# A change to a kernel

A Trainium2 kernel in raw Bass. Each change is traced through the code before it is run; then its result is given, and at the end why.

## The inputs

From the reference program:

~~~python
kernel_name = 'mk_seq_postln_d2_jaxref_r8_6058c7'
~~~

The reference program's inputs, by name, type and shape:

~~~text
L0_attn_resid: float32 [2, 2048, 128]
L0_attn_norm_w: float32 [128]
L0_attn_skip_w: float32 [256, 128]
L0_attn_in_w: float32 [256, 128]
L0_attn_conv_w: float32 [256, 1, 4]
L0_attn_conv_b: float32 [256]
L0_attn_Wd1: float32 [64, 256]
L0_attn_Wd2_w: float32 [256, 64]
L0_attn_Wd2_b: float32 [256]
L0_attn_WB: float32 [16, 256]
L0_attn_WC: float32 [16, 256]
L0_attn_A_log: float32 [256, 16]
L0_attn_W_D: float32 [256]
L0_attn_out_w: float32 [128, 256]
L0_ffn_weight: float32 [128, 128]
L0_ffn_bias: float32 [128]
L0_ffn_delta_w: float32 [128, 4]
L0_ffn_delta_act: float32 [1]
L1_attn_ln_gamma: float32 [128]
L1_attn_ln_beta: float32 [128]
L1_attn_Wq: float32 [128, 1024]
L1_attn_Wk: float32 [128, 1024]
L1_attn_Wv: float32 [128, 1024]
L1_attn_Wo: float32 [1024, 128]
L1_ffn_router_w: float32 [128, 8]
L1_ffn_router_b: float32 [8]
L1_ffn_sw1: float32 [128, 256]
L1_ffn_sb1: float32 [256]
L1_ffn_sw2: float32 [256, 128]
L1_ffn_sb2: float32 [128]
L1_ffn_rw1: float32 [8, 128, 256]
L1_ffn_rb1: float32 [8, 256]
L1_ffn_rw2: float32 [8, 256, 128]
L1_ffn_rb2: float32 [8, 128]
~~~

## The kernel

This version passes the check below. Parts that the changes do not touch are left out, as marked.

~~~python
from contextlib import ExitStack
import numpy as np
import concourse.bass as bass
from concourse import mybir
F32 = mybir.dt.float32
F32R = mybir.dt.float32r
BF16 = mybir.dt.bfloat16
U32 = mybir.dt.uint32
ALU = mybir.AluOpType
ACT = mybir.ActivationFunctionType
X_AXIS = mybir.AxisListType.X
P = 128
BANK = 512
BATCH, SEQ, D = 2, 2048, 128
TILES = SEQ // P
CHUNKS = SEQ // BANK
TPC = BANK // P
E, N, DDELTA, TAPS = 256, 16, 64, 4
EH = E // P
# ... lines 20 to 25 stand in the diff
PAIRS = HEADS // 2
EXPERTS, HID = 8, 256
HH = HID // P
EPS = 1e-5
EXP_LN = "natural_log_exp_and_others"
LN2 = float(np.log(2.0))
ROUND = float(1.5 * 2 ** 23)
def spread(ap, *dims):
    out = ap
    for _ in dims:
        out = out.unsqueeze(len(out.shape))
    return out.to_broadcast(list(ap.shape) + list(dims))
def sem_range(sems):
    return range(min(s.num for s in sems), max(s.num for s in sems) + 1)
class Phase:
    def __init__(self, nc):
        self.nc, self.ctx, self.sems = nc, ExitStack(), []
    def __enter__(self):
        self.ctx.__enter__()
        return self
    def __exit__(self, *a):
        return self.ctx.__exit__(*a)
    def sbuf(self, name, shape, dt=F32):
        return self.ctx.enter_context(self.nc.sbuf_tensor(name, shape, dt))
    def sem(self, name):
        s = self.ctx.enter_context(self.nc.semaphore(name))
        self.sems.append(s)
        return s
class Steps:
    def __init__(self, engine, sem):
        self.engine, self.sem, self.n = engine, sem, 0
    def mark(self, ins):
        self.n += 1
        ins.then_inc(self.sem, 1)
    def wait(self):
        self.engine.wait_ge(self.sem, self.n)
    def link(self, ins):
        self.mark(ins)
        self.wait()
def layer_norm_dve(nc, dve, st, x, tiles, tmp, stat, centred, squared, var_ready, rstd_rough, turn):
    mean, ss, y, t = (stat[:, i, 0:tiles] for i in range(4))
    st.link(nc.vector.reduce_sum(mean, x, X_AXIS))
    st.link(nc.vector.tensor_scalar(mean, mean, 1.0 / D, None, ALU.mult))
    nc.vector.tensor_tensor(x, x, spread(mean, D), ALU.subtract).then_inc(centred, 1)
    dve.wait_ge(squared, turn)
    st.link(nc.vector.reduce_sum(ss, tmp, X_AXIS))
    nc.vector.tensor_scalar(ss, ss, 1.0 / D, EPS, ALU.mult, ALU.add).then_inc(var_ready, 1)
    dve.wait_ge(rstd_rough, turn)
    newton(nc, st, y, ss, t)
    st.link(nc.vector.tensor_tensor(x, x, spread(y, D), ALU.mult))
def newton(nc, st, y, v, t):
    st.link(nc.vector.tensor_tensor(t, y, y, ALU.mult))
    st.link(nc.vector.tensor_tensor(t, t, v, ALU.mult))
    st.link(nc.vector.tensor_scalar(t, t, -0.5, 1.5, ALU.mult, ALU.add))
    st.link(nc.vector.tensor_tensor(y, y, t, ALU.mult))
def layer_norm_act(nc, act, st, x, tiles, tmp, stat, centred, squared, var_ready, rstd_rough, turn):
    ss, y = stat[:, 1, 0:tiles], stat[:, 2, 0:tiles]
    act.wait_ge(centred, turn)
    nc.scalar.activation(tmp, x, ACT.Square).then_inc(squared, 1)
    act.wait_ge(var_ready, turn)
    st.link(nc.scalar.activation(y, ss, ACT.Ln))
    nc.scalar.activation(y, y, ACT.Exp, scale=-0.5).then_inc(rstd_rough, 1)
def fp4_quantise(nc, st, x, blocks, amax, pow2, scale, gain, xs, pw, q, width=QBLOCK):
    st.link(nc.vector.tensor_reduce(amax, x, X_AXIS, ALU.max, apply_absolute_value=True))
    st.link(nc.vector.tensor_scalar(pow2, amax, 1e-30, None, ALU.max))
    st.link(nc.vector.tensor_scalar(pow2.bitcast(U32), pow2.bitcast(U32), 0x7F800000, None, ALU.bitwise_and))
    st.link(nc.vector.tensor_scalar(amax, amax, 0.0, None, ALU.is_equal))
    st.link(nc.vector.scalar_tensor_tensor(pow2, pow2, 0.25, amax, ALU.mult, ALU.add))
    st.link(nc.vector.tensor_tensor(scale, pow2, gain, ALU.mult))
    st.link(nc.vector.reciprocal(amax, scale))
    st.link(nc.vector.tensor_tensor(xs, x, spread(amax, width), ALU.mult))
    st.link(nc.vector.tensor_scalar(xs, xs, 6.0, -6.0, ALU.min, ALU.max))
    st.link(nc.vector.tensor_scalar(pw.bitcast(U32), xs.bitcast(U32), 0x7F800000, None, ALU.bitwise_and))
    st.link(nc.vector.tensor_scalar(pw, pw, 1.0, 4.0, ALU.max, ALU.min))
    st.link(nc.vector.scalar_tensor_tensor(xs, pw, 0.5 * ROUND, xs, ALU.mult, ALU.add))
    st.link(nc.vector.scalar_tensor_tensor(q, pw, -0.5 * ROUND, xs, ALU.mult, ALU.add))
def build(nc, ins, out):
    x_mid = [nc.dram_tensor(f"x_mid_{i}", (BATCH, SEQ, D), F32, kind="Internal").ap() for i in range(2)]
    with Phase(nc) as ph:
        ident = ph.sbuf("ident", [P, P])
        ident_bf = ph.sbuf("ident_bf", [P, P], BF16)
        ones = ph.sbuf("ones", [P, P])
        psum = ph.ctx.enter_context(nc.psum_tensor("psum", [P, 8 * BANK], F32))
# ... lines 109 to 130 left out
def phase1(nc, ins, x_out, ident, ident_bf, ones, psum):
    with Phase(nc) as ph:
# ... lines 133 to 142 left out
        w_d = ph.sbuf("w_d", [P, EH])
        decay = ph.sbuf("decay", [P, EH, N])
        pick = ph.sbuf("pick", [64, 2 * N, P], F32R)
# ... lines 146 to 156 left out
        with Phase(nc) as su, nc.Block() as block:
            pick_f = su.sbuf("pick_f", [64, 2 * N, P])
# ... lines 159 to 161 left out
            loads = [
# ... lines 163 to 168 left out
                (w_d[:], ins["W_D"]),
# ... lines 170 to 175 left out
            ] + [(bcd_wT[:, :, (2 * r + j) * N:(2 * r + j + 1) * N], ins[w].rearrange("(h p) n -> p h n", p=P))
                 for r in range(2) for j, w in enumerate(("WBT", "WCT"))]
            @block.sync
            def _(sp):
                for dst, src in loads:
                    sp.dma_start(dst, src).then_inc(weights, 16)
                sp.wait_ge(weights, 16 * len(loads))
            @block.gpsimd
            def _(pool):
                nc.gpsimd.memset(pick_f[:], 0.0).then_inc(memset, 1)
                pool.wait_ge(memset, 1)
                for r in range(2):
                    nc.gpsimd.affine_select(out=pick_f[:], in_=pick_f[:], compare_op=ALU.not_equal, fill=1.0,
                                            base=-2 * N * r, pattern=[[-1, 2 * N], [0, P]],
# ... lines 190 to 200 left out
            def _(dve):
                st = Steps(dve, step)
                dve.wait_ge(picked, 2)
                st.link(nc.vector.tensor_copy(pick[:], pick_f[:]))
                dve.wait_ge(act_done, 5)
                st.link(nc.vector.tensor_scalar(decay[:], decay[:], -1.0, None, ALU.mult))
                for k in range(TAPS):
                    st.link(nc.vector.tensor_tensor(tap_wT[:, k, :], in_wT[:], conv_rows[:, k, :], ALU.mult))
# ... lines 209 to 212 left out
                st.link(nc.vector.tensor_scalar(wq_small[:, 2, :], wq_small[:, 2, :], gain_act[:, 0:1], None, ALU.mult))
                nc.vector.tensor_tensor(view[0], blocks, spread(wq_small[:, 2, :], QBLOCK),
                                        ALU.mult).then_inc(w_quantised, 1)
# ... lines 216 to 230 left out
        xcT = ph.sbuf("xcT", [P, EH, SEQ])
        gate = ph.sbuf("gate", [P, EH, SEQ])
        delta = ph.sbuf("delta", [P, EH, SEQ])
        dx = ph.sbuf("dx", [P, EH, SEQ])
        bc = ph.sbuf("bc", [64, SEQ], F32R)
        carry = ph.sbuf("carry", [P, N, EH])
# ... lines 237 to 240 left out
def mixer_inputs(nc, ph, ins, b, m):
    resid, work, xnT, xcT, gate, delta, dx, bc = (m[k] for k in "resid work xnT xcT gate delta dx bc".split())
    tap_wT, skip_wT, bcd_wT, d2_wT = (m[k] for k in "tap_wT skip_wT bcd_wT d2_wT".split())
    conv_b, d2_b, norm_w, stat, psum, ident = (m[k] for k in "conv_b d2_b norm_w stat psum ident".split())
    with Phase(nc) as su, nc.Block() as block:
# ... lines 246 to 257 left out
        def _(dve):
# ... lines 259 to 262 left out
            st.link(nc.vector.tensor_tensor(work[:], resid[:], resid[:], ALU.mult))
            st.link(nc.vector.reduce_sum(ss, work[:], X_AXIS))
            nc.vector.tensor_scalar(ss, ss, 1.0 / D, EPS, ALU.mult, ALU.add).then_inc(var_ready, 1)
            dve.wait_ge(rstd_rough, 1)
            newton(nc, st, y, ss, t)
            nc.vector.tensor_tensor(work[:], resid[:], spread(y, D), ALU.mult).then_inc(normed, 1)
            for c in range(CHUNKS):
                dve.wait_ge(turned, c + 1)
                nc.vector.tensor_scalar(xnT[:, TAPS - 1 + c * BANK:TAPS - 1 + (c + 1) * BANK], banks(psum, c),
                                        norm_w[:, 0:1], None, ALU.mult).then_inc(xn_ready, 1)
            for c in range(CHUNKS):
                cols = slice(c * BANK, (c + 1) * BANK)
                dve.wait_ge(bcd_psum, c + 1)
                st.link(nc.vector.tensor_copy(bc[:, cols], banks(psum, 4 + c, parts=64)))
                nc.vector.tensor_tensor(bc[32:64, cols], psum[32:64, (4 + c) * BANK:(5 + c) * BANK],
                                        bc[32:64, cols].bitcast(F32), ALU.subtract).then_inc(bc_done, 1)
            for h in range(EH):
                for c in range(CHUNKS):
                    i = h * CHUNKS + c
                    dve.wait_ge(d2_psum, i + 1)
                    nc.vector.tensor_scalar(delta[:, h, c * BANK:(c + 1) * BANK], banks(psum, i % 4), d2_b[:, h:h + 1],
                                            0.0, ALU.add, ALU.max).then_inc(pos_done, 1)
            dve.wait_ge(soft, 1)
            dve.wait_ge(pos_done, EH * CHUNKS)
            st.link(nc.vector.tensor_tensor(delta[:], delta[:], big[:], ALU.add))
            st.link(nc.vector.tensor_tensor(dx[:], delta[:], xcT[:], ALU.mult))
        @block.scalar
        def _(act):
# ... lines 291 to 293 left out
            st.link(nc.scalar.activation(y, ss, ACT.Ln))
            nc.scalar.activation(y, y, ACT.Exp, scale=-0.5).then_inc(rstd_rough, 1)
            for dst, ready, done in ((xcT, conv_psum, conv_done), (gate, skip_psum, skip_done)):
                for h in range(EH):
                    for c in range(CHUNKS):
                        i = h * CHUNKS + c
                        act.wait_ge(ready, i + 1)
                        bias = conv_b[:, h:h + 1] if dst is xcT else 0.0
                        nc.scalar.activation(dst[:, h, c * BANK:(c + 1) * BANK], banks(psum, 4 * (dst is gate) + i % 4),
                                             ACT.Silu, bias=bias).then_inc(done, 1)
            for c in range(CHUNKS):
                act.wait_ge(bcd_psum, c + 1)
                nc.scalar.copy(delta_hid[64:P, c * BANK:(c + 1) * BANK],
                               psum[64:P, (4 + c) * BANK:(5 + c) * BANK]).then_inc(hid_done, 1)
            for h in range(EH):
                for c in range(CHUNKS):
                    i = h * CHUNKS + c
                    act.wait_ge(pos_done, i + 1)
                    nc.scalar.activation(big[:, h, c * BANK:(c + 1) * BANK], banks(psum, i % 4), ACT.Abs,
                                         bias=d2_b[:, h:h + 1]).then_inc(abs_done, 1)
            act.wait_ge(abs_done, EH * CHUNKS)
            st.link(nc.scalar.activation(big[:], big[:], ACT.Exp, scale=-1.0))
            nc.scalar.activation(big[:], big[:], ACT.Ln, bias=1.0).then_inc(soft, 1)
        @block.tensor
        def _(pe):
            pe.wait_ge(normed, 1)
            for c in range(CHUNKS):
                for j in range(TPC):
                    last = nc.tensor.transpose(psum[:, c * BANK + j * P:c * BANK + (j + 1) * P], work[:, c * TPC + j, :], ident[:])
                last.then_inc(turned, 1)
            pe.wait_ge(xn_ready, CHUNKS + 1)
            for h in range(EH):
                for c in range(CHUNKS):
                    i = h * CHUNKS + c
                    if i >= 4:
                        pe.wait_ge(conv_done, i - 3)
                    for k in range(TAPS):
                        last = nc.tensor.matmul(banks(psum, i % 4), tap_wT[:, k, h * P:(h + 1) * P],
                                                xnT[:, c * BANK + k:c * BANK + k + BANK], start=(k == 0), stop=(k == TAPS - 1))
                    last.then_inc(conv_psum, 1)
            for h in range(EH):
                for c in range(CHUNKS):
                    i = h * CHUNKS + c
                    if i >= 4:
                        pe.wait_ge(skip_done, i - 3)
                    nc.tensor.matmul(banks(psum, 4 + i % 4), skip_wT[:, h * P:(h + 1) * P],
                                     xnT[:, TAPS - 1 + c * BANK:TAPS - 1 + (c + 1) * BANK],
                                     start=True, stop=True).then_inc(skip_psum, 1)
            for c in range(CHUNKS):
                pe.wait_ge(conv_done, EH * CHUNKS)
                pe.wait_ge(skip_done, EH * CHUNKS)
                for h in range(EH):
                    last = nc.tensor.matmul(banks(psum, 4 + c), bcd_wT[:, h, :], xcT[:, h, c * BANK:(c + 1) * BANK],
                                            start=(h == 0), stop=(h == EH - 1))
                last.then_inc(bcd_psum, 1)
            for h in range(EH):
                for c in range(CHUNKS):
                    i = h * CHUNKS + c
                    pe.wait_ge(hid_done, c + 1)
                    if i >= 4:
                        pe.wait_ge(abs_done, i - 3)
                    nc.tensor.matmul(banks(psum, i % 4), d2_wT[64:P, h * P:(h + 1) * P],
                                     delta_hid[64:P, c * BANK:(c + 1) * BANK],
                                     start=True, stop=True).then_inc(d2_psum, 1)
    nc.all_engine_barrier(sems_to_clear=sem_range(su.sems))
def mixer_scan(nc, m):
    xcT, gate, delta, dx, bc, carry, decay, w_d, pick, psum, ident = (
        m[k] for k in "xcT gate delta dx bc carry decay w_d pick psum ident".split())
    b_rep = psum[:, 0:SCAN]
    c_rep = psum[:, SCAN:2 * SCAN]
    y_sum = psum[:, 2 * SCAN:4 * SCAN].rearrange("p (h s) -> p h s", h=EH)
    with Phase(nc) as su:
        c_sb = su.sbuf("c_sb", [P, SLOTS, SCAN])
        a_bar = su.sbuf("a_bar", [P, SLOTS, EH, SCAN])
        fed = su.sbuf("fed", [P, SLOTS, EH, SCAN])
        state = su.sbuf("state", [P, SLOTS, EH, SCAN])
        seen = su.sbuf("seen", [P, SLOTS, EH, SCAN])
        b_psum, c_psum, c_copied, a_ready, fed_ready, scanned, carried, seen_ready, summed, y_read, step = (
            su.sem(s) for s in "b_psum c_psum c_copied a_ready fed_ready scanned carried seen_ready summed y_read step".split())
        items = [(s, n) for s in range(SCANS) for n in range(N)]
# ... lines 374 to 389 stand in the diff
                    if n == 0 and s:
                        pe.wait_ge(y_read, s)
                    for h in range(EH):
                        for k in range(SCAN // BANK):
                            last = nc.tensor.matmul(y_sum[:, h, k * BANK:(k + 1) * BANK], ident[:],
# ... lines 395 to 405 stand in the diff
                    cols = slice(s * SCAN, (s + 1) * SCAN)
                    if i >= SLOTS:
                        act.wait_ge(scanned, i - SLOTS + 1)
                    for h in range(EH):
                        nc.scalar.activation(a_bar[:, i % SLOTS, h, :], delta[:, h, cols], ACT.Exp,
                                             scale=decay[:, h, n:n + 1]).then_inc(a_ready, 1)
                    act.wait_ge(c_psum, i + 1)
                    if i >= SLOTS:
                        act.wait_ge(seen_ready, i - SLOTS + 1)
                    nc.scalar.copy(c_sb[:, i % SLOTS, :], c_rep).then_inc(c_copied, 1)
            @block.vector
            def _(dve):
                st = Steps(dve, step)
                def feed(i):
                    s, n = items[i]
# ... lines 421 to 432 stand in the diff
                        dve.wait_ge(seen_ready, i - SLOTS + 1)
                        dve.wait_ge(carried, i - SLOTS + 1)
                    if s:
                        dve.wait_ge(carried, i - N + 1)
                    for h in range(EH):
                        last = nc.vector.tensor_tensor_scan(state[:, i % SLOTS, h, :], a_bar[:, i % SLOTS, h, :],
                                                            fed[:, i % SLOTS, h, :],
                                                            carry[:, n, h:h + 1] if s else 0.0, ALU.mult, ALU.add)
                        if h < EH - 1:
                            st.mark(last)
                    last.then_inc(scanned, 1)
# ... lines 444 to 457 stand in the diff
                    pool.wait_ge(scanned, i + 1)
                    pool.wait_ge(c_copied, i + 1)
                    if i >= SLOTS:
                        pool.wait_ge(summed, i - SLOTS + 1)
                    nc.gpsimd.tensor_tensor(seen[:, i % SLOTS], state[:, i % SLOTS],
                                            c_sb[:, i % SLOTS, :].unsqueeze(1).to_broadcast([P, EH, SCAN]),
                                            ALU.mult).then_inc(seen_ready, 1)
        nc.all_engine_barrier(sems_to_clear=sem_range(su.sems))
def mixer_output(nc, x_out, b, m):
    resid, work, dx, out_wT, stat, gain_act, ffn_parts, ffn_bias, psum, ident_bf = (
        m[k] for k in "resid work dx out_wT stat gain_act ffn_parts ffn_bias psum ident_bf".split())
    with Phase(nc) as su:
        pw = su.sbuf("pw", [P, TILES, D])
        q = su.sbuf("q", [P, TILES, D])
        qx = su.sbuf("qx", [P, TILES, D], BF16)
        qxT = su.sbuf("qxT", [P, SEQ], BF16)
        small = su.sbuf("small", [P, 3, TILES * NQ])
        projected, step, act_step, centred, squared, var_ready, rstd_rough = (
            su.sem(s) for s in "projected step act_step centred squared var_ready rstd_rough".split())
        quantised, turned, turned_sb, multiplied, stored = (su.sem(s) for s in "quantised turned turned_sb multiplied stored".split())
        norm = (centred, squared, var_ready, rstd_rough)
        with nc.Block() as block:
            @block.tensor
            def _(pe):
                for t in range(TILES):
                    for h in range(EH):
                        last = nc.tensor.matmul(psum[:, t * P:(t + 1) * P], dx[:, h, t * P:(t + 1) * P], out_wT[:, h, :],
                                                start=(h == 0), stop=(h == EH - 1))
                    last.then_inc(projected, 1)
                pe.wait_ge(quantised, 1)
                for c in range(CHUNKS):
                    turn = psum[:, (4 + c) * BANK:(4 + c) * BANK + BANK // 2].bitcast(BF16)
                    for j in range(TPC):
                        last = nc.tensor.transpose(turn[:, j * P:(j + 1) * P], qx[:, c * TPC + j, :], ident_bf[:])
                    last.then_inc(turned, 1)
                for t in range(TILES):
                    pe.wait_ge(turned_sb, t // TPC + 1)
                    for k in range(3):
                        last = nc.tensor.matmul(psum[:, t * P:(t + 1) * P], qxT[:, t * P:(t + 1) * P], ffn_parts[:, k, :],
                                                start=(k == 0), stop=(k == 2))
                    last.then_inc(multiplied, 1)
            @block.vector
            def _(dve):
                st = Steps(dve, step)
                flat = lambda ap: ap.rearrange("p t d -> p (t d)")
                for c in range(CHUNKS):
                    dve.wait_ge(projected, TPC * (c + 1))
                    cols = slice(c * BANK, (c + 1) * BANK)
                    st.link(nc.vector.scalar_tensor_tensor(flat(resid[:])[:, cols], flat(resid[:])[:, cols], 2.0,
                                                           banks(psum, c), ALU.mult, ALU.add))
                layer_norm_dve(nc, dve, st, resid[:], TILES, work[:], stat, *norm, 1)
                cut = lambda ap: ap.rearrange("p t (g w) -> p (t g) w", w=QBLOCK)
                fp4_quantise(nc, st, cut(resid[:]), TILES * NQ, small[:, 0, :], small[:, 1, :], small[:, 2, :],
                             gain_act[:, 0:1].to_broadcast([P, TILES * NQ]), cut(work[:]), cut(pw[:]), cut(q[:]))
                nc.vector.tensor_tensor(cut(qx[:]), cut(q[:]), spread(small[:, 1, :], QBLOCK),
                                        ALU.mult).then_inc(quantised, 1)
                st.link(nc.vector.tensor_tensor(resid[:], resid[:], ffn_bias[:].unsqueeze(1).to_broadcast([P, TILES, D]), ALU.add))
                for c in range(CHUNKS):
                    dve.wait_ge(turned, c + 1)
                    nc.vector.tensor_copy(qxT[:, c * BANK:(c + 1) * BANK],
                                          psum[:, (4 + c) * BANK:(4 + c) * BANK + BANK // 2].bitcast(BF16)).then_inc(turned_sb, 1)
                for c in range(CHUNKS):
                    dve.wait_ge(multiplied, TPC * (c + 1))
                    cols = slice(c * BANK, (c + 1) * BANK)
                    st.link(nc.vector.tensor_tensor(flat(resid[:])[:, cols], flat(resid[:])[:, cols], banks(psum, c), ALU.add))
                layer_norm_dve(nc, dve, st, resid[:], TILES, work[:], stat, *norm, 2)
            @block.scalar
            def _(act):
                st = Steps(act, act_step)
                for turn in (1, 2):
                    layer_norm_act(nc, act, st, resid[:], TILES, work[:], stat, *norm, turn)
        with nc.Block() as block:
            @block.sync
            def _(sp):
                for c in range(CHUNKS):
                    sp.dma_start(tokens(x_out, b, c), resid[:, c * TPC:(c + 1) * TPC, :]).then_inc(stored, 16)
                sp.wait_ge(stored, 16 * CHUNKS)
        nc.all_engine_barrier(sems_to_clear=sem_range(su.sems))
def phase2(nc, ins, x_in, x_out, ident, ident_bf, ones, psum):
    with Phase(nc) as ph:
# ... lines 538 to 549 left out
        common = {k: x for k, x in locals().items() if k not in ("nc", "x_in", "x_out", "ins", "ph")}
        with Phase(nc) as su:
            zero_one = su.sbuf("zero_one", [P, BANK])
            loaded, filled, step = (su.sem(s) for s in ("loaded", "filled", "step"))
            with nc.Block() as block:
# ... lines 555 to 560 left out
                def _(dve):
                    st = Steps(dve, step)
                    st.link(nc.vector.memset(zero_one[:], 0.0))
                    spots = [(s, h, slice(c * BANK, (c + 1) * BANK)) for s in range(2) for h in range(2) for c in range(CHUNKS)]
                    for s, h, cols in spots:
                        spare = slice(64 * (1 - h), 64 * (1 - h) + 64)
                        nc.vector.tensor_copy(k_main[spare, s, h, cols], zero_one[spare, :]).then_inc(filled, 1)
                        nc.vector.tensor_copy(q_main[spare, s, h, cols], zero_one[spare, :]).then_inc(filled, 1)
                    dve.wait_ge(filled, 2 * len(spots))
                    st.link(nc.vector.memset(zero_one[:], 1.0))
                    for s, h, cols in spots:
                        at = 64 * (1 - h)
                        nc.vector.tensor_copy(k_main[at:at + 2, s, h, cols], zero_one[at:at + 2, :]).then_inc(filled, 1)
# ... lines 574 to 581 left out
def attention_input(nc, x_in, b, m):
    xaT, attnT, stat, gamma, beta, psum, ident = (m[k] for k in "xaT attnT stat gamma beta psum ident".split())
    with Phase(nc) as su:
# ... lines 585 to 589 left out
        with nc.Block() as block:
# ... lines 591 to 595 left out
            def _(dve):
# ... lines 597 to 600 left out
                nc.vector.nop().then_inc(normed, 1)
                for c in range(CHUNKS):
                    dve.wait_ge(turned, c + 1)
                    nc.vector.tensor_scalar(xaT[:, c * BANK:(c + 1) * BANK], banks(psum, c), gamma[:, 0:1], beta[:, 0:1],
                                            ALU.mult, ALU.add).then_inc(turned_sb, 1)
# ... lines 606 to 632 left out
def hi(h):
    return slice(64 * h, 64 * h + 64)
def lo(h):
    return slice(64 * (1 - h), 64 * (1 - h) + 64)
def piece(c):
    return slice(c * BANK, (c + 1) * BANK)
# ... lines 639 to 642 left out
def make_shift(nc, st, quarters, maxima, shift):
    st.link(nc.vector.reduce_max(maxima, quarters.rearrange("p (n k) -> p n k", k=CHUNKS), X_AXIS))
    st.link(nc.vector.tensor_scalar(maxima, maxima, -1.0, None, ALU.mult))
    st.link(nc.vector.tensor_copy(shift[:, :, 0], maxima))
    return nc.vector.tensor_tensor(shift[:, :, 1], maxima, shift[:, :, 0], ALU.subtract)
def turn_shift(nc, dst, shift, ident_bf):
    for h in range(2):
        at = 64 * (1 - h)
        for j in range(TPC):
            last = nc.tensor.matmul(dst[at:at + 2, j * P:(j + 1) * P], shift[:, h * TPC + j, :], ident_bf[:],
                                    start=True, stop=True)
    return last
def project(nc, dst, w, xaT, i):
    c = i % CHUNKS
    if i < 2 * CHUNKS:
        return nc.tensor.matmul(dst, w[:, 1 - i // CHUNKS, :], xaT[:, piece(c)], start=True, stop=True)
    for j in range(TPC):
        last = nc.tensor.matmul(dst[:, j * P:(j + 1) * P], xaT[:, (c * TPC + j) * P:(c * TPC + j + 1) * P], w[:, 2, :],
# ... lines 661 to 669 left out
def rest_parts(nc, done, src, main, cross, i):
    c = piece(i % CHUNKS)
    for h in range(2):
        at = lo(h) if i < CHUNKS else hi(h)
        last = nc.vector.tensor_tensor(cross[at, h, c], src[hi(h), :], main[hi(h), h, c].bitcast(F32), ALU.subtract)
        if h == 0:
            last.then_inc(done, 1)
    return last
def attention_first(nc, ins, m):
    xaT, w_qkv, w_o, v, k_main, k_cross, q_main, q_cross, ident_bf, psum = (
        m[k] for k in "xaT w_qkv w_o v k_main k_cross q_main q_cross ident_bf psum".split())
    with Phase(nc) as su:
# ... lines 682 to 690 left out
        with nc.Block() as block:
# ... lines 692 to 718 left out
            def _(act):
# ... lines 720 to 728 left out
                for h in range(2):
                    at = 64 * (1 - h)
                    nc.scalar.copy(qm[at:at + 2, h, piece(0)], shift_bank[at:at + 2, :]).then_inc(shift_read, 1)
# ... lines 732 to 748 left out
def attention_pairs(nc, ins, couple, m):
# ... lines 750 to 754 left out
    for u, (g, kt) in enumerate(units):
        what = BANK7_AT.get(kt)
        if what in ("den", "out") and g:
            uses.append((what, g - 1, u))
        elif what is not None and what not in ("den", "out"):
            uses.append((what, g, u))
    uses += [("den", GC - 1, len(units)), ("out", GC - 1, len(units))]
    at_unit = {u: k for k, (what, g, u) in enumerate(uses) if u < len(units)}
    use_of = {(what, g): k for k, (what, g, u) in enumerate(uses)}
    with Phase(nc) as su:
# ... lines 765 to 785 left out
        with nc.Block() as block:
# ... lines 787 to 801 left out
            def _(pe):
# ... lines 803 to 807 left out
                def scores(u):
# ... lines 809 to 816 left out
                    for h in range(2):
                        dst = s_bank(u)[:, piece(h)]
                        cols = piece(g % CHUNKS)
                        nc.tensor.matmul(dst, km[:, h, kt * P:(kt + 1) * P], qm[:, h, cols], start=True, stop=False)
                        last = nc.tensor.matmul(dst, kc[:, h, kt * P:(kt + 1) * P], qc[:, h, cols], start=False, stop=True)
# ... lines 822 to 832 left out
                def use_bank7(k):
                    what, g, _ = uses[k]
                    if k:
                        pe.wait_ge(bank7_free, k)
                    if what == "den":
# ... lines 838 to 840 left out
                    elif what == "out":
                        pe.wait_ge(o_ready, g + 1)
                        last = nc.tensor.matmul(bank7, w_o[:, g // CHUNKS, :], o_raw[:], start=True, stop=True)
                    elif what == "shift":
                        pe.wait_ge(shift_ready, g + 1)
                        last = turn_shift(nc, bank7, shift, ident_bf)
                    else:
                        w, = buffers(g + CHUNKS, w_qkv)
                        if g % CHUNKS == 0 and what == 0:
                            pe.wait_ge(weights, 64 * (g // CHUNKS + 1))
                        last = project(nc, bank7, w, xaT, 3 * (g % CHUNKS) + what)
# ... lines 852 to 866 left out
            def _(act):
                nc.scalar.preload_act_table_set(EXP_LN)
                def read_bank7(k):
                    what, g, _ = uses[k]
                    if what == "out":
                        return
                    act.wait_ge(bank7_full, k + 1)
                    if what == "den":
# ... lines 875 to 877 left out
                    elif what == "shift":
                        qm, = buffers(g + 1, q_main)
                        for h in range(2):
                            at = 64 * (1 - h)
                            last = nc.scalar.copy(qm[at:at + 2, h, piece((g + 1) % CHUNKS)], bank7[at:at + 2, :])
                            last.then_inc(shift_read, 1)
                        act.wait_ge(shift_read, 2 * (g + 1))
                        nc.scalar.nop().then_inc(bank7_free, 1)
                    else:
                        i = 3 * (g % CHUNKS) + what
# ... lines 888 to 916 left out
            def _(pool):
                n = 0
                for u, (g, kt) in enumerate(units):
# ... lines 920 to 924 left out
                    if kt == BY_GPSIMD[0]:
                        if g >= 2:
                            pool.wait_ge(den_ready, g - 1)
                        nc.gpsimd.tensor_scalar(sums, src, 1.0, 1.0, ALU.mult, ALU.mult).then_inc(added_g, 1)
                    else:
                        pool.wait_ge(added_g, n)
                        nc.gpsimd.tensor_tensor(sums, sums, src, ALU.add).then_inc(added_g, 1)
                    n += 1
            @block.vector
            def _(dve):
                st = Steps(dve, step)
                def read_bank7(k):
                    what, g, _ = uses[k]
                    if what == "den":
                        dve.wait_ge(rec_rough, g + 1)
                        nc.vector.tensor_tensor(newt[:], rec[:], bank7, ALU.mult).then_inc(bank7_free, 1)
                        dve.wait_ge(bank7_free, k + 1)
                        st.link(nc.vector.scalar_tensor_tensor(rec[:], newt[:], -2.0, rec[:], ALU.add, ALU.mult))
                        dve.wait_ge(o_copied, g + 1)
                        nc.vector.scalar_tensor_tensor(o_raw[:], o_raw[:], -1.0, rec[:], ALU.mult, ALU.mult).then_inc(o_ready, 1)
                    elif what == "out":
                        dve.wait_ge(bank7_full, k + 1)
                        cols = piece(g % CHUNKS)
                        nc.vector.tensor_tensor(attnT[:, cols], attnT[:, cols], bank7, ALU.add).then_inc(bank7_free, 1)
                    elif what != "shift" and 3 * (g % CHUNKS) + what < 2 * CHUNKS:
                        i = 3 * (g % CHUNKS) + what
# ... lines 951 to 954 left out
                for u, (g, kt) in enumerate(units):
# ... lines 956 to 958 left out
                    if kt == 0 and g:
                        dve.wait_ge(added_v, added)
                        dve.wait_ge(added_g, g * len(BY_GPSIMD))
                        nc.vector.tensor_tensor(den_v[:], den_v[:], den_g[:, (g - 1) % 2], ALU.add).then_inc(den_ready, 1)
# ... lines 963 to 967 left out
                    if kt in BY_VECTOR:
# ... lines 969 to 973 left out
                        else:
                            dve.wait_ge(added_v, added)
                            nc.vector.tensor_tensor(den_v[:], den_v[:], p[:, u % LIVE], ALU.add).then_inc(added_v, 1)
# ... lines 977 to 981 left out
                nc.vector.tensor_tensor(den_v[:], den_v[:], den_g[:, (GC - 1) % 2], ALU.add).then_inc(den_ready, 1)
# ... lines 983 to 986 left out
def attention_output(nc, x_in, x_out, b, m):
    attnT, stat, psum, ident = (m[k] for k in "attnT stat psum ident".split())
    with Phase(nc) as su:
# ... lines 990 to 995 left out
        with nc.Block() as block:
# ... lines 997 to 1008 left out
            def _(dve):
# ... lines 1010 to 1012 left out
                for c in range(CHUNKS):
                    dve.wait_ge(turned, c + 1)
                    cols = slice(c * BANK, (c + 1) * BANK)
                    st.link(nc.vector.tensor_tensor(flat[:, cols], flat[:, cols], banks(psum, c), ALU.add))
# ... lines 1017 to 1028 left out
def phase3(nc, ins, x_in, out, ident, ident_bf, ones, psum):
# ... lines 1030 to 1033 left out
    with Phase(nc) as ph:
# ... lines 1035 to 1042 left out
        with Phase(nc) as su:
# ... lines 1044 to 1055 left out
            with nc.Block() as block:
                @block.sync
                def _(sp):
                    for dst, src in loads:
                        sp.dma_start(dst, src).then_inc(loaded, 16)
# ... lines 1061 to 1082 left out
        with nc.Fori(0, groups) as g, Phase(nc) as su:
            (loaded, step, act_step, turned, turned_sb, logits, biased, exped, weighted, w_turned, w_turned_sb,
             up_psum, hid_ready, down_psum, down_read, scaled, summed, centred, squared, var_ready, rstd_rough, stored) = (
                su.sem(s) for s in (
                    "loaded step act_step turned turned_sb logits biased exped weighted w_turned w_turned_sb up_psum "
                    "hid_ready down_psum down_read scaled summed centred squared var_ready rstd_rough stored").split())
# ... lines 1089 to 1092 left out
            with nc.Block() as block:
# ... lines 1094 to 1097 left out
                def _(pe):
# ... lines 1099 to 1114 left out
                    def down(e):
# ... lines 1116 to 1120 left out
                        for j in range(TPC):
                            dst = down_bank(e)[:, j * P:(j + 1) * P]
                            if e == ALL - 1:
                                nc.tensor.matmul(dst, weightT[:, j * P:(j + 1) * P], down_b[:], start=True, stop=False)
                            for k in range(HH):
                                last = nc.tensor.matmul(dst, hid[:, e % 2, k, j * P:(j + 1) * P], down_w[:, e, k, :],
# ... lines 1127 to 1156 left out
                def _(dve):
# ... lines 1158 to 1161 left out
                    st.link(nc.vector.tensor_tensor(probs[:], small_bank[:, 0:TPC * EXPERTS].rearrange("p (t e) -> p t e", e=EXPERTS),
                                                    router_b[:].unsqueeze(1).to_broadcast([P, TPC, EXPERTS]), ALU.add))
# ... lines 1164 to 1168 left out
                    st.link(nc.vector.tensor_tensor(probs[:], probs[:], wide(col[:, 0, :]), ALU.mult))
# ... lines 1170 to 1172 left out
                    for k in range(2):
                        st.link(nc.vector.reduce_max(col[:, 0, :], left[:], X_AXIS))
                        st.link(nc.vector.tensor_tensor(mask[:], left[:], wide(col[:, 0, :]), ALU.is_equal))
                        st.link(nc.vector.tensor_tensor(mask[:], mask[:], ordered, ALU.mult))
                        st.link(nc.vector.tensor_reduce(col[:, 1, :], mask[:], X_AXIS, ALU.min))
                        st.link(nc.vector.tensor_tensor(mask[:], ordered, wide(col[:, 1, :]), ALU.is_equal))
                        st.link(nc.vector.scalar_tensor_tensor(left[:], mask[:], -2.0, left[:], ALU.mult, ALU.add))
                    st.link(nc.vector.tensor_scalar(mask[:], left[:], 0.0, None, ALU.is_lt))
                    nc.vector.tensor_tensor(w, mask[:], probs[:], ALU.mult).then_inc(weighted, 1)
                    dve.wait_ge(weighted, 1)
                    for e in range(ALL):
                        dve.wait_ge(down_psum, e + 1)
                        src = down_bank(e).rearrange("p (t d) -> p t d", d=D)
                        if e < ALL - 1:
                            if e >= 2:
                                dve.wait_ge(summed, e - 1)
                            nc.vector.tensor_tensor(part[:, e % 2], src, spread(weight[:, :, e], D), ALU.mult).then_inc(down_read, 1)
                        else:
                            dve.wait_ge(summed, EXPERTS)
                            st.link(nc.vector.tensor_tensor(mixed[:], mixed[:], src, ALU.add))
                    layer_norm_dve(nc, dve, st, mixed[:], TPC, work[:], stat, *norm, 1)
                @block.gpsimd
                def _(pool):
                    pool.wait_ge(loaded, 16)
                    for e in range(EXPERTS):
                        pool.wait_ge(down_read, e + 1)
                        if e:
                            pool.wait_ge(summed, e)
                        nc.gpsimd.tensor_tensor(mixed[:], x[:] if e == 0 else mixed[:], part[:, e % 2], ALU.add).then_inc(summed, 1)
# ... lines 1202 to 1207 left out
def lay_out(**inputs):
    def c(a):
        return np.ascontiguousarray(a)
    i = {k: np.asarray(v) for k, v in inputs.items()}
# ... lines 1212 to 1227 left out
def kernel(**inputs):
# ... lines 1229 to 1231 left out
    arrays = {f"in_{name}": a for name, a in lay_out(**inputs).items()}
    ins = {name[3:]: nc.dram_tensor(name, a.shape, mybir.dt.from_np(a.dtype), kind="ExternalInput").ap()
           for name, a in arrays.items()}
# ... lines 1235 to 1237 left out
~~~

## The check

Each version is built for the chip and then run in the instruction-level simulator with its race detector on. The run must end, and the outputs must be finite and agree with the reference within bounds. A version can fail by a data race, a semaphore race, a deadlock, NaN or inf, wrong values, a read of memory that it has not written, or a refusal by the build. The simulator fills memory that was never written with NaN and refuses most reads of bytes that still belong to an earlier tile.

## Change 1, to the kernel above

~~~diff
--- before.py
+++ after.py
@@ -20,6 +20,7 @@
 SCAN = 1024
 SCANS = SEQ // SCAN
 SLOTS = 2
+LEAD = 3
 QBLOCK = 32
 NQ = D // QBLOCK
 HEADS, DH = 16, 64
@@ -374,16 +375,18 @@
         with nc.Block() as block:
             @block.tensor
             def _(pe):
-                def replicate(i):
+                def replicate(i, what):
+                    if i >= len(items):
+                        return
                     s, n = items[i]
-                    for what, dst, done, free in ((0, b_rep, b_psum, fed_ready), (1, c_rep, c_psum, c_copied)):
-                        if i >= 1:
-                            pe.wait_ge(free, i)
-                        for k in range(SCAN // BANK):
-                            at = s * SCAN + k * BANK
-                            last = nc.tensor.matmul(dst[:, k * BANK:(k + 1) * BANK], pick[:, what * N + n, :],
-                                                    bc[:, at:at + BANK], start=True, stop=True)
-                        last.then_inc(done, 1)
+                    dst, done, free = ((b_rep, b_psum, fed_ready), (c_rep, c_psum, c_copied))[what]
+                    if i >= 1:
+                        pe.wait_ge(free, i)
+                    for k in range(SCAN // BANK):
+                        at = s * SCAN + k * BANK
+                        last = nc.tensor.matmul(dst[:, k * BANK:(k + 1) * BANK], pick[:, what * N + n, :],
+                                                bc[:, at:at + BANK], start=True, stop=True)
+                    last.then_inc(done, 1)
                 def sum_states(i):
                     s, n = items[i]
                     pe.wait_ge(seen_ready, i + 1)
@@ -395,11 +398,13 @@
                                                     seen[:, i % SLOTS, h, k * BANK:(k + 1) * BANK],
                                                     start=(n == 0), stop=(n == N - 1))
                     last.then_inc(summed, 1)
-                replicate(0)
+                for i in range(LEAD):
+                    replicate(i, 0)
+                    replicate(i, 1)
                 for i in range(len(items)):
-                    if i + 1 < len(items):
-                        replicate(i + 1)
+                    replicate(i + LEAD, 0)
                     sum_states(i)
+                    replicate(i + LEAD, 1)
             @block.scalar
             def _(act):
                 for i, (s, n) in enumerate(items):
@@ -421,12 +426,26 @@
                     dve.wait_ge(b_psum, i + 1)
                     nc.vector.tensor_tensor(fed[:, i % SLOTS], dx[:, :, s * SCAN:(s + 1) * SCAN],
                                             b_rep.unsqueeze(1).to_broadcast([P, EH, SCAN]), ALU.mult).then_inc(fed_ready, 1)
+                def finish(s):
+                    cols = slice(s * SCAN, (s + 1) * SCAN)
+                    dve.wait_ge(summed, N * (s + 1))
+                    for h in range(EH):
+                        last = nc.vector.scalar_tensor_tensor(dx[:, h, cols], xcT[:, h, cols], w_d[:, h:h + 1],
+                                                              y_sum[:, h, :], ALU.mult, ALU.add)
+                        if h < EH - 1:
+                            st.mark(last)
+                    last.then_inc(y_read, 1)
+                    dve.wait_ge(y_read, s + 1)
+                    st.wait()
+                    st.link(nc.vector.tensor_tensor(dx[:, :, cols], dx[:, :, cols], gate[:, :, cols], ALU.mult))
                 feed(0)
                 for i, (s, n) in enumerate(items):
                     if i + 1 < len(items):
                         if i + 1 >= SLOTS:
                             dve.wait_ge(scanned, i + 2 - SLOTS)
                         feed(i + 1)
+                    if s and n == LEAD - 2:
+                        finish(s - 1)
                     dve.wait_ge(a_ready, EH * (i + 1))
                     dve.wait_ge(fed_ready, i + 1)
                     if i >= SLOTS:
@@ -444,14 +463,7 @@
                     dve.wait_ge(scanned, i + 1)
                     st.wait()
                     nc.vector.tensor_copy(carry[:, n, :].unsqueeze(2), state[:, i % SLOTS, :, SCAN - 1:SCAN]).then_inc(carried, 1)
-                    if n == N - 1:
-                        cols = slice(s * SCAN, (s + 1) * SCAN)
-                        dve.wait_ge(summed, i + 1)
-                        for h in range(EH):
-                            st.link(nc.vector.scalar_tensor_tensor(dx[:, h, cols], xcT[:, h, cols], w_d[:, h:h + 1],
-                                                                   y_sum[:, h, :], ALU.mult, ALU.add))
-                        st.link(nc.vector.tensor_tensor(dx[:, :, cols], dx[:, :, cols], gate[:, :, cols], ALU.mult))
-                        nc.vector.nop().then_inc(y_read, 1)
+                finish(SCANS - 1)
             @block.gpsimd
             def _(pool):
                 for i, (s, n) in enumerate(items):
~~~

### Trace

1. The diff, hunk by hunk.
   - A module constant `LEAD = 3`. No buffer.
   - `replicate(i, what)` handles one half per call: `what=0` writes `b_rep` (PSUM banks 0-1, semaphores `b_psum`/`fed_ready`), and `what=1` writes `c_rep` (banks 2-3, `c_psum`/`c_copied`). It returns for `i >= 32`.
   - The PE driver issues items 0, 1, 2 up front, then per step `replicate(i+3, 0)`, `sum_states(i)`, `replicate(i+3, 1)`.
   - New `finish(s)` on DVE: reads `y_sum` (banks 4-7), `xcT`, `w_d` and `gate`, writes `dx`, increments `y_read` and `step`.
   - `finish(0)` is called at `s=1, n=1` (i=17), after `feed(18)`.
   - The old block at `n == N-1`, with its `nop` increment, goes. `finish(1)` follows the loop.

2. Reuse of `b_rep`. The line is `if i >= 1: pe.wait_ge(free, i)` with `free = fed_ready`.
   - Replicate(1,0) needs 1, so feed(0) has read banks 0-1. Replicate(2,0) needs 2. At PE step 0, replicate(3,0) needs 3, which is feed(2). At step 15, replicate(18,0) needs 18, which is feed(17). The last is replicate(31,0) at step 28, needing 31.
   - Only feed increments `fed_ready`, once per item, in order. Could item i overwrite before feed(i-1) has read? The count i means feeds 0..i-1 have completed, so it cannot.
   - In the other direction, feed(i) waits `b_psum` at i+1, incremented by the last matmul of replicate(i,0). Matmuls complete in program order by the Trainium skill's TensorE page, so both banks are ready.

3. Reuse of `c_rep`. Replicate(i,1) waits `c_copied` at i, which means ScalarE's copy i-1 is done, and copy i waits `c_psum` at i+1. The gap between the two halves no longer matters, since the banks and semaphores are disjoint.

4. Does the three-item lead start up without a circle?
   - Prologue: replicate(0,0) and (0,1) need nothing. Feed(0) gives `fed_ready` 1; copy 0 gives `c_copied` 1. Replicate(1,0) gives `b_psum` 2, and feed(1) runs in DVE trip 0 with no `scanned` wait because 1 < SLOTS. ScalarE trip 1 likewise has no slot wait, so replicate(2,1) gets its `c_copied` 2.
   - PE step 0: replicate(3,0) needs feed(2), in DVE trip 1, which waits `scanned` 1. Scan 0 needs `a_ready` 2 and `fed_ready` 1, and neither depends on a sum. It goes ahead.
   - Sum_states(0) needs `seen_ready` 1: pool item 0 needs `scanned` 1 and `c_copied` 1. Both are reached.
   - Replicate(3,1) needs `c_copied` 3: ScalarE trip 2 needs `scanned` 1, `c_psum` 3 (prologue) and `seen_ready` 1. All reached.

5. A middle trip, PE step i.
   - Replicate(i+3,0) needs feed(i+2), which needs scan i and `b_psum` i+3, issued at step i-1. Scan i needs `seen_ready` i-1, which is pool item i-2; that needs `summed` i-3. PE has already finished sums up to i-1. No circle.
   - Replicate(i+3,1) needs copy i+2, which needs `seen_ready` i+1, pool item i, needing `summed` i-1. It also needs `c_psum` i+3, from step i-1. Closed.

6. The seam between the scans, where `finish(0)` sits. Question: does PE block on something that lies after `finish(0)` on DVE, while finish waits for PE?
   - Finish(0) waits `summed` 16, from sum_states(15) at PE step 15. Before it on PE stands replicate(18,0), needing `fed_ready` 18, which is feed(17) in DVE trip 16. That is earlier than finish.
   - Feed(18), just ahead of finish in trip 17, needs `b_psum` 19 from replicate(18,0), issued before the sum. Fine.
   - Sum_states(15) needs pool item 15: `scanned` 16, `c_copied` 16, `summed` 14. All available.
   - PE step 16 begins with replicate(19,0), needing `fed_ready` 19, which is feed(18), placed before finish. Then sum_states(16) needs `seen_ready` 17 (scan 16, done in trip 16) and `y_read` 1, which finish(0) gives without needing sum 16.
   - At the end of step 15, replicate(18,1) needs copy 17: `scanned` 16, `c_psum` 18, `seen_ready` 16, none of which needs finish.
   - DVE then resumes trip 17 with `a_ready` 36 from ScalarE trip 17, needing only `scanned` 16. No hang at the seam.

7. Can `y_sum` be overwritten before finish(0) has read it? The first writer is sum_states(16), behind `pe.wait_ge(y_read, s)` with s=1. `y_read` is incremented only by the second `scalar_tensor_tensor`, the h=1 read. The h=0 read precedes it on VectorE, whose queue the Trainium skill calls strict FIFO, with the next op starting only after the pipe drains. So both halves are read at `y_read` 1. Banks 0-3, which PE fills meanwhile, are separate from 4-7.

8. Read-after-write on `dx` in `finish`. The gate multiply reads both halves. The VectorE page warns that the drain does not make such a read safe without a semaphore. The lines `dve.wait_ge(y_read, s + 1)` and `st.wait()` cover h=1 and h=0 respectively. `y_read` goes 1 then 2, matching s+1. `step` counts `st.mark` and `link` in `finish` and in the scans, and every mark is waited for on the same engine; no increment competes.

9. Is `dx` still being read when finish(0) writes columns 0:1024? Feed(15) was the last reader of those columns, and trip 15 waited `fed_ready` 16. Feed(17) and feed(18) read 1024:2048, which is disjoint. Finish(1) writes 1024:2048 after trip 31 waited `fed_ready` 32. The older half was gated in the same way and is not touched again in the scan.

10. The tail. Steps 29-31 call replicate with 32 to 34 and return. Sum_states(31) needs `seen_ready` 32, from pool item 31, which needs `summed` 30. Finish(1) waits 32, and its last multiply is linked, so `dx` is complete before the closing barrier. The deferred finish does not disturb `carry`: trip 17 still waits `carried` at 2 for its n=1 column, and finish touches neither `carry` nor `state`.

11. Operands and names. The `scalar_tensor_tensor` takes one PSUM tensor, one SBUF tensor and a `[P,1]` scalar, all starting at partition 0, so one PSUM input is kept. `finish` refers to `st`, defined above it. `y_read` was already allocated, so the cleared range is unchanged. Lines 639-642 and others are left out and could rebind `LEAD`; nothing printed does.

12. Weighing. The riskiest new access is sum_states(16) overwriting `y_sum` after the postponed read, and `pe.wait_ge(y_read, 1)` against the increment on the second read closes it. The riskiest circle, PE three items ahead against finish(0) in trip 17, opens because feed(18) comes before the finish. No fault was found, so the forecast is a pass.

Verdict before the run: it passes the check (chance of passing: 92 in 100).

### Result

The version passed the check.

## Why change 1 passed

A near version deadlocked:

~~~text
DeadlockException: Deadlock detected!
simulate(): machine quiescent with 38 timeline(s) still parked — deadlock:
  core 0 I-1252: parked on SemWait { wait: SyncWait { sync_type: semaphore, id: 136, ant_name: Some("summed"), wait_mode: sem_ge_imm, wait_value: Some(16), wait_reg: None }, receive_overhead_ns: 7 }
  core 0 I-1538: parked on SemWait { wait: SyncWait { sync_type: semaphore, id: 133, ant_name: Some("scanned"), wait_mode: sem_ge_imm, wait_value: Some(17), wait_reg: None }, receive_overhead_ns: 8 }
[cut]
~~~

From that version to this one:

~~~diff
--- before.py
+++ after.py
@@ -427,4 +427,16 @@
                     nc.vector.tensor_tensor(fed[:, i % SLOTS], dx[:, :, s * SCAN:(s + 1) * SCAN],
                                             b_rep.unsqueeze(1).to_broadcast([P, EH, SCAN]), ALU.mult).then_inc(fed_ready, 1)
+                def finish(s):
+                    cols = slice(s * SCAN, (s + 1) * SCAN)
+                    dve.wait_ge(summed, N * (s + 1))
+                    for h in range(EH):
+                        last = nc.vector.scalar_tensor_tensor(dx[:, h, cols], xcT[:, h, cols], w_d[:, h:h + 1],
+                                                              y_sum[:, h, :], ALU.mult, ALU.add)
+                        if h < EH - 1:
+                            st.mark(last)
+                    last.then_inc(y_read, 1)
+                    dve.wait_ge(y_read, s + 1)
+                    st.wait()
+                    st.link(nc.vector.tensor_tensor(dx[:, :, cols], dx[:, :, cols], gate[:, :, cols], ALU.mult))
                 feed(0)
                 for i, (s, n) in enumerate(items):
@@ -433,4 +445,6 @@
                             dve.wait_ge(scanned, i + 2 - SLOTS)
                         feed(i + 1)
+                    if s and n == LEAD - 2:
+                        finish(s - 1)
                     dve.wait_ge(a_ready, EH * (i + 1))
                     dve.wait_ge(fed_ready, i + 1)
@@ -450,12 +464,5 @@
                     st.wait()
                     nc.vector.tensor_copy(carry[:, n, :].unsqueeze(2), state[:, i % SLOTS, :, SCAN - 1:SCAN]).then_inc(carried, 1)
-                    if n == N - 1:
-                        cols = slice(s * SCAN, (s + 1) * SCAN)
-                        dve.wait_ge(summed, i + 1)
-                        for h in range(EH):
-                            st.link(nc.vector.scalar_tensor_tensor(dx[:, h, cols], xcT[:, h, cols], w_d[:, h:h + 1],
-                                                                   y_sum[:, h, :], ALU.mult, ALU.add))
-                        st.link(nc.vector.tensor_tensor(dx[:, :, cols], dx[:, :, cols], gate[:, :, cols], ALU.mult))
-                        nc.vector.nop().then_inc(y_read, 1)
+                finish(SCANS - 1)
             @block.gpsimd
             def _(pool):
~~~

PE now issues `replicate(i + LEAD, 0)` before `sum_states(i)`. At step 15, `sum_states(15)`, which brings `summed` to 16, stands behind `replicate(18, 0)`, which waits `fed_ready` 18. That count comes from `feed(17)`, issued by DVE in trip 16. The rule, from the code: a DVE wait for `summed` 16 must come after `feed(17)`.

The near version kept that wait under `if n == N - 1`, in trip 15. By then only `feed(16)` had been issued. DVE waits for the sum, PE for `feed(17)`, and neither moves. The message shows a park on `summed` at 16. The one on `scanned` at 17 is likely Pool's item 16 or ScalarE's trip 18, downstream of the stopped DVE. PE's own wait is not in the printed part, so its link is read from the code.

Here `if s and n == LEAD - 2` puts `finish(0)` in trip 17, after `feed(18)`. `fed_ready` 18 is therefore reachable first. PE then stops at `sum_states(16)` on `y_read` 1, which `finish(0)` supplies. The last call, after the loop, needs only `summed` 32. The `y_read` wait keeps `sum_states(16)` off `y_sum` until `finish(0)` has read it.

The trace in hindsight. The forecast was right. Step 6 decided it: it names `replicate(18,0)` ahead of the sum, places `feed(17)` in trip 16, and finds both ahead of `finish(0)`; that is the near version's deadlock avoided.

Step 7 has one false ground: "with the next op starting only after the pipe drains". The VectorE page adds that a next op that is not held starts earlier, and these two start on the same partitions. Strict FIFO and the increment on the second read remain; the simulator accepted the ordering, which settles nothing about the chip.

Step 12 gives a wrong reason when it says that the circle opens "because feed(18) comes before the finish". By step 6's own count, `replicate(18,0)` needs `feed(17)`, and `feed(18)` could follow the finish without a hang.

The counts in steps 2 to 6 and 10 recount correctly. Step 11 leaves open a rebinding of `LEAD` on left-out lines; the pass shows no harm from one.

To carry over. When a producer loop is moved several items ahead, list what now stands before each sum on its queue, and check that a consumer's wait for that sum comes after the consumer's own steps that free those earlier items.
